# A change to a kernel

A Trainium2 kernel in raw Bass. Each change is traced through the code before it is run; then its result is given, and at the end why.

## The inputs

From the reference program:

~~~python
kernel_name = 'mk_gnn_ffn_d4_gnn_r32_2f7deb'
~~~

The reference program's inputs, by name, type and shape:

~~~text
x: float32 [625, 256]
src: int32 [10000]
dst: int32 [10000]
edge_type_2: int32 [10000]
L0_gnn_W_l: float32 [256, 256]
L0_gnn_W_r: float32 [256, 256]
L0_gnn_b_r: float32 [256]
L0_ffn_ln1_w: float32 [256]
L0_ffn_ln2_w: float32 [256]
L0_ffn_wq: float32 [256, 256]
L0_ffn_wk: float32 [128, 256]
L0_ffn_wv: float32 [128, 256]
L0_ffn_wo: float32 [256, 256]
L0_ffn_router_w: float32 [8, 256]
L0_ffn_w1: float32 [8, 682, 256]
L0_ffn_w2: float32 [8, 256, 682]
L0_ffn_w3: float32 [8, 682, 256]
L1_gnn_W_rel: float32 [2, 256, 256]
L1_gnn_b_rel: float32 [2, 256]
L1_gnn_W_ih: float32 [1024, 256]
L1_gnn_b_ih: float32 [1024]
L1_gnn_b_hh: float32 [1024]
L1_gnn_W1: float32 [128, 256]
L1_gnn_b1: float32 [128]
L1_gnn_W2: float32 [128, 128]
L1_gnn_b2: float32 [128]
L1_gnn_W3: float32 [256, 128]
L1_gnn_b3: float32 [256]
L1_ffn_gamma: float32 [256]
L1_ffn_beta: float32 [256]
L1_ffn_Wr: float32 [256, 8]
L1_ffn_br: float32 [8]
L1_ffn_W1: float32 [8, 256, 512]
L1_ffn_b1: float32 [8, 512]
L1_ffn_W2: float32 [8, 512, 256]
L1_ffn_b2: float32 [8, 256]
L2_gnn_W_u: float32 [8, 256]
L2_gnn_b_u: float32 [8]
L2_gnn_W_v: float32 [8, 256]
L2_ffn_router_w: float32 [8, 256]
L2_ffn_w1: float32 [8, 256, 256]
L2_ffn_b1: float32 [8, 256]
L2_ffn_w2: float32 [8, 256, 256]
L2_ffn_b2: float32 [8, 256]
L3_gnn_dWl1: float32 [3, 256, 256]
L3_gnn_dWr1: float32 [3, 256, 256]
L3_gnn_db1: float32 [3, 256]
L3_gnn_dWl2: float32 [3, 256, 256]
L3_gnn_dWr2: float32 [3, 256, 256]
L3_gnn_db2: float32 [3, 256]
L3_gnn_pool_w: float32 [3, 256]
L3_gnn_uWl1: float32 [2, 256, 256]
L3_gnn_uWr1: float32 [2, 256, 256]
L3_gnn_ub1: float32 [2, 256]
L3_gnn_uWl2: float32 [2, 256, 256]
L3_gnn_uWr2: float32 [2, 256, 256]
L3_gnn_ub2: float32 [2, 256]
L3_ffn_W1: float32 [256, 1024]
L3_ffn_b1: float32 [1024]
L3_ffn_Wg: float32 [1024, 8]
L3_ffn_bg: float32 [8]
L3_ffn_Wd: float32 [8, 1024, 256]
L3_ffn_bd: float32 [8, 256]
~~~

## The kernel

This version passes the check below. Parts that the changes do not touch are left out, as marked.

~~~python
from contextlib import ExitStack
import numpy as np
import concourse.bass as bass
from concourse import mybir
F32 = mybir.dt.float32
BF16 = mybir.dt.bfloat16
F16 = mybir.dt.float16
I32 = mybir.dt.int32
ALU = mybir.AluOpType
ACT = mybir.ActivationFunctionType
AX = mybir.AxisListType
N = 625
D = 256
E = 10000
TP = 125
NT = N // TP
# ... lines 17 to 30 left out
SLOTS = 128
# ... lines 32 to 42 left out
NTH = {L: j for j, L in enumerate(PICKS)}
def rounds(L, i):
    b = i % AHEAD[L]
    earlier = sum(len(range(b, BLOCKS[M], AHEAD[M])) for M in PICKS if M < L and b < AHEAD[M])
# ... lines 47 to 49 left out
    earlier = sum(len(range(b, BLOCKS[M], BUFFERS[M])) for M in BUFFERS if M < L and b < BUFFERS[M])
# ... lines 51 to 55 left out
class Fields:
    def __init__(self, *fields):
        self.at, self.size = {}, 0
        for name, width in fields:
            self.at[name] = (self.size, width)
            self.size += width
    def __call__(self, tensor, name, parts=128):
        a, w = self.at[name]
        return tensor[0:parts, a:a + w]
CONST = Fields(("ident", 128), ("ones", 128), ("iota", 626), ("cos", NT * 64), ("sin", NT * 64),
               ("causal", TP), ("before", TP), ("before8", 64), ("groups", 2 * NG), ("cummean", 3 * 313))
# ... lines 67 to 69 left out
COLS = Fields(("ln1_w", KD), ("ln2_w", KD), ("b_rel", 2 * KD), ("b_ih", 6), ("b_hh", 6), ("g_b1", 1), ("g_b2", 1),
# ... lines 71 to 77 left out
def build(nc, io, out):
    with ExitStack() as ctx:
# ... lines 80 to 83 left out
        const = sb("const", [128, CONST.size])
# ... lines 85 to 92 left out
        X = sb("X", [TP, NT, D])
        XN = sb("XN", [TP, NT, D])
        XWE = sb("XWE", [TP, NT, D + 1])
        ROOT = sb("ROOT", [TP, NT, D])
        XT = sb("XT", [128, KD, N])
        ST = sb("ST", [128, KD, N])
        AT = sb("AT", [TP, NT, N])
        MB = sb("MB", [128, NT * N])
        arena = sb("arena", [128, max(2 * NT * N, WG.size)])
        ring = sb("ring", [128, 2, SLOT0])
        HT = sb("HT", [128, 8 * N])
        col = sb("col", [TP, 256])
# ... lines 105 to 113 left out
        scratch = sb("scratch", [TP, 2 * NT * NX * NX])
# ... lines 115 to 119 left out
        PS = ctx.enter_context(nc.psum_tensor("PS", [128, 8, 512], F32))
        PF = PS[:, :, :].rearrange("p b n -> p (b n)")
        ident = CONST(const, "ident")
        ones = CONST(const, "ones")
# ... lines 124 to 131 left out
        chain = sem("chain")
# ... lines 133 to 141 left out
        scores_full, nmax_ready, probs_ready = sem("scores_full"), sem("nmax_ready"), sem("probs_ready")
        pt_full, pt_copied, y_out_full, y_taken = (sem(x) for x in ("pt_full", "pt_copied", "y_out_full", "y_taken"))
# ... lines 144 to 167 left out
        def view(tensor, at, parts, *shape):
            size = int(np.prod(shape))
            v = tensor[0:parts, at:at + size]
            if len(shape) == 2:
                v = v.rearrange("p (a b) -> p a b", a=shape[0])
            if len(shape) == 3:
                v = v.rearrange("p (a b c) -> p a b c", a=shape[0], b=shape[1])
            return v
        gate64 = view(scratch, 0, TP, 2, NT, NX * NX)
        nodes = view(MB, 0, TP, 3 * ET).bitcast(I32).rearrange("p (a e) -> p a e", a=3)
        nodef = view(MB, 3 * ET, TP, 3, ET)
        iota16 = view(MB, 6 * ET, TP, 313).bitcast(F16)
        src_hot = HT[0:TP, 0:GE * 313].bitcast(BF16).rearrange("p (q n) -> p q n", q=GE)
        dst_hot = HT[0:TP, GE * 313:GE * (313 + TP)].bitcast(BF16).rearrange("p (q n) -> p q n", q=GE)
        inside = view(HT, 2000, TP, NT, ET)
        local = view(HT, 2400, TP, NT, ET)
# ... lines 184 to 194 stand in the diff
        XH = view(HT, 0, TP, NT, NX * 33)
        ex = view(HT, NT * NX * 33, TP, 2, N)
        raw = [view(ring[:, b, :], 1100, TP, NT, N) for b in range(2)]
        turned_h = [view(arena, b * NT * N, TP, NT, N) for b in range(2)]
        sums_t = ROOT[0:33, :, :].rearrange("p t n -> p (t n)")[:, 0:N]
        zz = ST
        vcol = gate[:, 0]
        maskb = view(MB, 0, TP, NT, N)
        wn = col[:, 244:247]
        no_edge = col[:, 240:241]
        XL = {1: view(MB, 0, TP, 3, D), 2: view(MB, 768, TP, 2, D), 3: view(MB, 1280, TP, 1, D)}
        XLT = {1: view(MB, 1536, 128, KD, 313), 2: view(MB, 2162, 128, KD, 157)}
        SKIP = {0: view(ring[:, 0, :], 8 * D, TP, NT, D), 1: view(ring[:, 1, :], 8 * D, TP, 3, D)}
        PT = view(HT, 0, TP, NT, 313)
        BM = view(HT, NT * 313, TP, NT, 313)
        ADJ = {1: view(HT, 2 * NT * 313, TP, 3, 313), 2: view(HT, (2 * NT + 3) * 313, TP, 2, 157)}
# ... lines 211 to 213 left out
        ST2 = view(MB, 0, 128, KD, N)
        scoreb = scratch[:, 0:N]
        v02 = gate[:, 1]
        xt_of = {1: XT, 2: XT}
# ... lines 218 to 231 left out
        chosen = view(MB, 0, TP, 24).bitcast(BF16).rearrange("p (t e) -> p t e", e=NX)
        order = view(MB, 24, TP, NT + 1, NX)
        passed = view(MB, 72, TP, NT + 1, NX, 4)
        full = view(MB, 264, TP, NT + 1, NX)
        ahead8 = view(MB, 312, TP, NX, NX)
        ahead = view(MB, 376, TP, NX)
        skipped = view(MB, 384, TP, NX)
        place = view(MB, 392, TP, NT, NX)
        blk = view(MB, 432, TP, NT, NX)
        blk0 = view(MB, 472, TP, NT, NX)
        where_rows = view(MB, 752, TP, 4 * NT)
        in_block_rows = view(MB, 772, TP, 2 * NT * MOST)
        values_rows = view(MB, 942, TP, 2 * NT * MOST).bitcast(BF16)
        in_slot_rows = view(MB, 1112, TP, 2 * NT * SLOTS // 2).bitcast(BF16)
        ended_rows = view(MB, 1752, 1, (MOST - NX) * NX)
        share = view(MB, 1824, TP, NT)
# ... lines 248 to 250 left out
        xs_rows = {0: view(spare, 2 * NT * D, 128, 4, D), 1: view(spare, 2 * NT * D, 128, 4, D),
                   3: view(HT, 0, 128, 4, HID3)}
        xs = {0: [view(HT, 3 * M0 * SLOTS + b * D, 128, KD, SLOTS) for b in range(2)],
              1: [view(HT, 2 * M1 * SLOTS + b * D, 128, KD, SLOTS) for b in range(2)],
              3: [view(w0, b * HID3, 128, M3, SLOTS) for b in range(2)]}
        ST_flat = ST[:, :, :].rearrange("p k n -> p (k n)")
# ... lines 257 to 263 left out
        hidden_rows = ([view(w1, b * HID3, TP, HID3) for b in range(3)]
                       + [view(XWE[:, :, :].rearrange("p t n -> p (t n)"), 0, TP, HID3), view(MB, 1840, TP, HID3)])
        acted1 = [view(HT, b * M1 * SLOTS, 128, M1, SLOTS) for b in range(2)]
        gated = [view(HT, b * M0 * 128, 128, M0, SLOTS) for b in range(2)]
        swish = view(HT, 2 * M0 * 128, 128, M0, SLOTS)
# ... lines 269 to 271 left out
        def hot(L):
            return MB[0:TP, 512:512 + NT * PICKS[L] * NX].rearrange("p (t k e) -> p t k e", t=NT, k=PICKS[L])
        def picked(L):
            return MB[0:TP, 592:592 + 2 * NT * PICKS[L] * NX].rearrange("p (c t k e) -> p c t k e", c=2, t=NT, k=PICKS[L])
# ... lines 276 to 291 left out
        def _(pe):
# ... lines 293 to 303 left out
            def emptied():
                pe.wait_ge(act_free, n["a"])
                pe.wait_ge(dve_free, n["v"])
            def transposes(src, rows_=N, wait=True):
                ts = tiles(rows_)
                for part in (ts[:4], ts[4:]):
                    if not part:
                        continue
                    banks = dve_bank(), act_bank()
                    for t, c0, c in part:
                        if wait:
                            n["xn"] += 1
                            pe.wait_ge(xn_ready, n["xn"])
                        mm = [pe.transpose(PS[:, banks[k], c0 - part[0][1]:c0 - part[0][1] + c],
                                           src[0:c, t, k * 128:(k + 1) * 128], ident[0:c, 0:c]) for k in range(KD)]
                    mm[0].then_inc(dve_full, 1)
                    mm[1].then_inc(act_full, 1)
# ... lines 321 to 325 left out
            def sage_sums(adj, rows_, adj_tiles=False):
                ts = tiles(rows_)
                emptied()
                for t, c0, c in ts:
# ... lines 330 to 332 left out
                    for s, s0, sc in ts:
                        mm = pe.matmul(PS[0:c, bank, 0:D + 1], adj[0:sc, s, c0:c0 + c], XWE[0:sc, s, :],
# ... lines 335 to 349 left out
            def logits_turned(src_t, w, kk):
# ... lines 351 to 358 left out
                for t, c0, c in tiles(N):
                    mm = pe.transpose(PS[0:TP, bank, t * NX:(t + 1) * NX], combT[:, c0:c0 + c], ident[0:NX, 0:NX])
                mm.then_inc(dve_full, 1)
            def bias2(which):
                pe.wait_ge(comb_ready, which)
                for part in (range(4), range(4, 5)):
                    bank = act_bank()
                    for t in part:
                        mm = pe.transpose(PS[0:NX, bank, (t - part[0]) * TP:(t - part[0] + 1) * TP],
                                          comb[:, t, :], ident[0:TP, 0:TP])
# ... lines 369 to 385 left out
            def edges():
# ... lines 387 to 395 left out
                emptied()
                for t, c0, c in tiles(N):
                    root_tile(dve_bank(), XT, wv(w0, W0, "wl", KD), c0, c).then_inc(dve_full, 1)
                emptied()
                pe.wait_ge(ranges_ready, 1)
                for d in range(NT):
# ... lines 402 to 424 left out
                    for k in range(KD):
                        pe.matmul(PS[0:TP, 5 + d % 3, 0:D], XT[:, k, d * TP:(d + 1) * TP],
# ... lines 427 to 437 left out
            def layer0_attention():
                transposes(ROOT)
                emptied()
                wqkv = wv(w0, W0, "wqkv", KD)
                for t, c0, c in tiles(N):
                    bank = dve_bank()
                    for k in range(KD):
                        mm = pe.matmul(PS[0:c, bank, :], XT[:, k, c0:c0 + c], wqkv[:, k, :],
                                       start=(k == 0), stop=(k == KD - 1))
                    mm.then_inc(dve_full, 1)
                for t, c0, c in tiles(N):
                    pe.wait_ge(rope_ready, t + 1)
                    bank = dve_bank()
                    for k in range(3):
                        mm = pe.transpose(PS[:, bank, k * TP:(k + 1) * TP], qk[:, t, k * 128:(k + 1) * 128],
# ... lines 453 to 512 stand in the diff
                    mm.then_inc(dve_full, 1)
            def places(L):
                bank = dve_bank()
                pe.wait_ge(pattern_ready, 3)
                pe.wait_ge(chosen_ready, NTH[L] + 1)
                pe.matmul(PS[0:TP, bank, 0:(NT + 1) * NX], upper, chosen.rearrange("p t e -> p (t e)"),
                          start=True, stop=False)
                for t in range(NT):
                    later = NT - t
# ... lines 522 to 534 left out
            def turn_rows(L, i):
# ... lines 536 to 539 left out
                for k in range(KD):
                    mm = pe.transpose(PS[:, 7, k * 128:(k + 1) * 128], xs_rows[L][:, i % depth, k * 128:(k + 1) * 128],
                                      ident)
                mm.then_inc(xs_full[L], 1)
            def layer0_moe():
                transposes(ROOT)
                emptied()
                logits(XT, wv(w0, W0, "router", KD), KD)
                places(0)
                slot_table(0)
                emptied()
                def up(i):
# ... lines 552 to 558 left out
                    for bank, ms in enumerate(((0, 1), (2, 3), (4,))):
                        w = len(ms) * SLOTS
                        for j in range(2):
                            for m in ms:
                                at = j * w + (m - ms[0]) * SLOTS
                                for k in range(KD):
                                    mm = pe.matmul(PS[:, bank, at:at + SLOTS], both[:, j, k, m * 128:(m + 1) * 128],
# ... lines 566 to 590 left out
            def moe(L, blocks, floats1):
                hid = HT[:, 0:blocks * N].rearrange("p (m n) -> p m n", m=blocks)
                per = 2 * blocks
                with pe.Fori(0, NX // 2) as i:
                    for b in range(2):
# ... lines 596 to 598 left out
                        for half, (c0, c) in enumerate(HALVES):
# ... lines 600 to 618 left out
            def layer1_gnn():
                transposes(XN)
                emptied()
                w_rel = W1(w1, "w_rel").rearrange("p (r k n) -> p r k n", r=2, k=KD)
                for r in range(2):
                    feature_major(w_rel[:, r], KD, KD, XT)
                    pe.wait_ge(act_free, n["a"])
                    for t, c0, c in tiles(N):
                        bank = dve_bank()
                        root_tile(bank, ST, w_rel[:, r], c0, c).then_inc(dve_full, 1)
# ... lines 629 to 640 left out
                feature_major(wv(w1, W1, "w_ih", KD), KD, 6, ST)
                pe.wait_ge(cell_ready, 2)
                feature_major(wv(w1, W1, "w1", KD), KD, 1, XT)
                pe.wait_ge(act_free, n["a"])
                feature_major(wv(w1, W1, "w2", 1), 1, 1, ST[:, 0:1, :])
                pe.wait_ge(act_free, n["a"])
                for t, c0, c in tiles(N):
                    bank = dve_bank()
                    pe.matmul(PS[0:c, bank, 0:D], ST[:, 1, c0:c0 + c], W1(w1, "w3"), start=True,
                              stop=True).then_inc(dve_full, 1)
                emptied()
# ... lines 652 to 691 left out
            def layer2_gnn():
# ... lines 693 to 709 left out
                steps = NX * NT
# ... lines 711 to 718 left out
                def turn(n_):
                    q, pt = n_ % 2, 4 + 2 * (n_ % 2)
                    pe.wait_ge(gat_exp, n_ + 1)
                    if n_ >= 2:
                        pe.wait_ge(gat_pt, n_ - 1)
                    for s in range(NT):
                        at = pt * 512 + s * 128
                        mm = pe.transpose(PF[0:TP, at:at + TP], ex[:, q, s * TP:(s + 1) * TP], ident[0:TP, 0:TP])
                    mm.then_inc(gat_tr, 1)
                def output(h, sources):
                    if sources[0] == 0:
                        pe.wait_ge(gat_pt, (h + 1) * NT)
                        if h == NX - 1:
                            pe.wait_ge(raw_done, NX * NT)
                        elif h:
                            pe.wait_ge(gat_taken, h)
                    for s in sources:
                        for half, (c0, c) in enumerate(HALVES):
                            mm = pe.matmul(PS[0:33, sums_bank(h) + half, 0:c], XH[:, s, h * 33:(h + 1) * 33],
                                           turned_h[h % 2][:, s, c0:c0 + c], start=(s == 0), stop=(s == NT - 1))
                    if sources[-1] == NT - 1:
                        mm.then_inc(gat_full, 1)
# ... lines 741 to 925 left out
        def _(dve):
            n = {"v": 0, "chain": 0, "norm": 0}
            def link(ins):
                n["chain"] += 1
                ins.then_inc(chain, 1)
                dve.wait_ge(chain, n["chain"])
            def taken(ins):
                ins.then_inc(dve_free, 1)
# ... lines 934 to 943 left out
            def turned(pt):
                return PF[0:TP, pt * 512:pt * 512 + NT * 128].rearrange("p (k n) -> p k n", k=NT)[:, :, 0:TP]
# ... lines 946 to 988 left out
            def take_transposes(dst, rows_=N, scale=None, bias=None):
                ts = tiles(rows_)
                for part in (ts[:4], ts[4:]):
                    if not part:
                        continue
                    c0, c1 = part[0][1], part[-1][1] + part[-1][2]
                    b = bank()
                    if scale is None:
                        taken(dve.tensor_copy(dst[:, 0, c0:c1], PS[:, b, 0:c1 - c0]))
                    elif bias is None:
                        taken(dve.tensor_scalar(dst[:, 0, c0:c1], PS[:, b, 0:c1 - c0], scale[:, 0:1], None, ALU.mult))
                    else:
                        taken(dve.tensor_scalar(dst[:, 0, c0:c1], PS[:, b, 0:c1 - c0], scale[:, 0:1], bias[:, 0:1],
                                                ALU.mult, ALU.add))
# ... lines 1003 to 1012 left out
            def sage(rows_, level, first, finish):
                ts = tiles(rows_)
                rd = 80 + 8 * level
                for t, c0, c in ts:
# ... lines 1017 to 1020 left out
                    ins = dve.scalar_tensor_tensor(ROOT[0:c, t, :], PS[0:c, b, 0:D], col[0:c, rd + t:rd + t + 1],
# ... lines 1022 to 1077 left out
            def mix_rows(L):
                chained()
                for t in range(NT):
                    dve.wait_ge(mixed_in[t], 32 * (NTH[L] + 1))
                    for k in range(PICKS[L]):
                        ins = dve.scalar_tensor_tensor(X[:, t, :], mixed[L][:, t, k, :], mixes(L)[:, t, k:k + 1],
# ... lines 1084 to 1092 left out
            def routing(L):
# ... lines 1094 to 1149 left out
                link(dve.tensor_reduce(ahead, ahead8, AX.X, ALU.add))
                link(dve.scalar_tensor_tensor(skipped, ahead, NX - 1.0, e8, ALU.add, ALU.subtract))
                dve.tensor_tensor(blk0, full[:, 0:NT, :], every(e8), ALU.add)
                link(dve.scalar_tensor_tensor(blk, full[:, 0:NT, :], 1.0, every(skipped), ALU.min, ALU.mult))
                link(dve.tensor_tensor(blk, blk, blk0, ALU.add))
                for c, v in enumerate((place, blk)):
                    ins = dve.tensor_tensor(picked_[:, c], hot_, v.unsqueeze(2).broadcast_to([TP, NT, K, NX]), ALU.mult)
                link(ins)
                link(dve.tensor_reduce(where_, picked_.rearrange("p c t k e -> p c (t k) e"), AX.X, ALU.add))
# ... lines 1159 to 1168 left out
                e1 = CONST(const, "iota", 1)
# ... lines 1170 to 1173 left out
                link(dve.tensor_reduce(spill[:, 0:more], ended(L), AX.X, ALU.add))
                dve.tensor_scalar(spill_i[:, 0:more], spill[:, 0:more], NX - 1.0, None, ALU.min).then_inc(spill_ready, 1)
                b = bank()
                taken(dve.tensor_copy(table[:, 0:2 * blocks], PS[:, b, 0:2 * blocks]))
# ... lines 1178 to 1208 left out
            def edges():
# ... lines 1210 to 1214 left out
                dve.tensor_copy(iota16, CONST(const, "iota", TP))
                dve.memset(XWE[:, :, D:D + 1], 1.0)
# ... lines 1217 to 1222 left out
                for d in range(NT):
                    ins = dve.tensor_scalar(scratch[:, d * ET:(d + 1) * ET], local[:, d, :], 0.0, None, ALU.is_ge)
                link(ins)
                for d in range(NT):
                    dve.scalar_tensor_tensor(inside[:, d, :], local[:, d, :], float(TP),
                                             scratch[:, d * ET:(d + 1) * ET], ALU.is_lt,
                                             ALU.mult).then_inc(inside_ready, 1)
                dve.wait_ge(inside_ready, NT)
                for d in range(NT):
                    ins = dve.scalar_tensor_tensor(local[:, d, :], nodef[:, 2, :], float(TP), local[:, d, :],
                                                   ALU.mult, ALU.add)
                link(ins)
                for d in range(NT):
                    ins = dve.scalar_tensor_tensor(local[:, d, :], local[:, d, :], 1.0, inside[:, d, :],
# ... lines 1237 to 1245 left out
                dve.tensor_reduce(found, PS[0:1, 7, 0:NT * ET].rearrange("p (d g q) -> p d g q", d=NT, q=GE), AX.X,
                                  ALU.add).then_inc(dve_free, 4)
                dve.wait_ge(dve_free, 4)
                take_transposes(XT)
                link(dve.tensor_scalar(found, found, 0.0, None, ALU.is_gt))
                weights = CONST(const, "groups", 1).rearrange("p (a g) -> p a g", a=2)
                for j, v in enumerate((first, last)):
                    link(dve.tensor_tensor(v, found, weights[:, j:j + 1, :].broadcast_to([1, NT, NG]), ALU.mult))
                    link(dve.tensor_reduce(lim[:, j, :], v, AX.X, ALU.max))
# ... lines 1255 to 1281 left out
                dve.wait_ge(adj_copied, NT)
                dve.wait_ge(adj_copied_act, NT)
                for d in range(NT):
                    cut = slice(d * TP, (d + 1) * TP)
                    dve.tensor_tensor(AT[:, :, cut], A0T[:, :, cut], A1T[:, :, cut], ALU.add).then_inc(at_ready, 1)
            def layer0_gnn():
                dve.wait_ge(at_ready, NT)
                dve.wait_ge(root_ready, NT)
                sage(N, 0, True, add_to_x)
# ... lines 1291 to 1296 stand in the diff
                cos = CONST(const, "cos", TP).rearrange("p (t n) -> p t n", t=NT)
                sin = CONST(const, "sin", TP).rearrange("p (t n) -> p t n", t=NT)
                for t in range(NT):
                    b = bank()
                    src = PS[0:TP, b, 0:384].rearrange("p (h n) -> p h n", h=6)
                    r0 = rope[:, 0, :].rearrange("p (h n) -> p h n", h=6)
                    r1 = rope[:, 1, :].rearrange("p (h n) -> p h n", h=6)
                    def per_head(v, n0, n1):
                        return v[:, t, n0:n1].unsqueeze(1).broadcast_to([TP, 6, n1 - n0])
# ... lines 1306 to 1356 stand in the diff
                own_banks()
            def layer0_moe():
                rms_norm()
                dve.tensor_tensor(X[:, :, :], X[:, :, :], XN[:, :, :], ALU.add).then_inc(chain, 1)
                n["chain"] += 1
                take_transposes(XT, scale=COLS(cols, "ln2_w"))
                dve.memset(chosen[:, NT, :], 0.0)
                for b in range(2):
                    dve.memset(gated[b][:, M0 - 1, :], 0.0)
# ... lines 1366 to 1368 left out
                for i in range(BLOCKS[0]):
                    if i >= 2:
                        dve.wait_ge(ys_full[0], i - 1)
                    for bank, ms in enumerate(((0, 1), (2, 3), (4,))):
                        dve.wait_ge(silu_ready, 3 * i + bank + 1)
                        w, m = len(ms) * SLOTS, ms[0]
                        ins = dve.tensor_tensor(gated[i % 2][:, m:m + len(ms), :], swish[:, m:m + len(ms), :],
                                                PS[:, bank, w:2 * w].rearrange("p (m n) -> p m n", n=SLOTS), ALU.mult)
                        if bank == 2:
                            ins = dve.tensor_tensor(gated[i % 2][SPLIT:TAIL0, M0 - 1, :], swish[SPLIT:TAIL0, M0 - 1, :],
# ... lines 1379 to 1386 left out
            def layer1_gnn():
# ... lines 1388 to 1390 left out
                take_transposes(XT)
                for r in range(2):
                    for t in range(NT):
                        b = bank()
                        taken(dve.tensor_tensor(msg[r][:, t, 0:D], PS[0:TP, b, 0:D],
# ... lines 1396 to 1402 left out
                for k in range(KD):
                    dve.wait_ge(cell_tanh, k + 1)
                    dve.tensor_tensor(XT[:, k, :], lstm[:, 4 + k, :], ST2[:, k, :], ALU.mult).then_inc(cell_ready, 1)
                dve.wait_ge(x_biased, 1)
                add_and_measure()
            def layer1_moe():
# ... lines 1409 to 1411 left out
                take_transposes(XT, scale=COLS(cols, "gamma"), bias=COLS(cols, "beta"))
# ... lines 1413 to 1428 left out
                for t in range(NT):
                    b = bank()
                    taken(dve.tensor_tensor(X[:, t, :], X[:, t, :], PS[0:TP, b, 0:D], ALU.add))
                own_banks()
                mix_rows(1)
            def layer2_gnn():
                layer_norm(X, XN, True, measured=True)
                take_transposes(XT)
# ... lines 1437 to 1443 left out
                taken(dve.tensor_copy(vcol, PS[0:TP, b, 0:NT * NX].rearrange("p (t e) -> p t e", t=NT)))
# ... lines 1445 to 1452 left out
                out_h = scratch[:, 0:NT * 32]
                def masked(h, t):
                    if t == 0:
                        dve.wait_ge(u_full, h + 1)
                    dve.tensor_tensor_reduce(raw[h % 2][:, t, :], PF[0:TP, 0:N], maskb[:, t, :],
                                             1.0, -3.0e38, ALU.subtract, ALU.max,
# ... lines 1459 to 1470 left out
                def count_edges(s):
                    h, t, pt = s // NT, s % NT, 4 + 2 * (s % 2)
# ... lines 1473 to 1475 left out
                    dve.tensor_tensor(turned_h[h % 2][:, :, t * TP:(t + 1) * TP], turned(pt),
                                      AT[:, :, t * TP:(t + 1) * TP], ALU.mult).then_inc(gat_pt, 1)
                def normalise(h):
# ... lines 1479 to 1482 left out
                    link(dve.reciprocal(rden, den))
# ... lines 1484 to 1535 left out
            def layer3_gnn():
                layer_norm(X, XN, True, measured=True)
                score = col[:, 168:168 + NT]
                rank = col[:, 176:176 + NT]
                tie = [col[:, 184 + 8 * j:184 + 8 * j + NT] for j in range(2)]
                for i in range(3):
# ... lines 1542 to 1549 left out
                    def dot(t, c):
                        dve.tensor_tensor_reduce(scratch[0:c, (t % 2) * D:(t % 2 + 1) * D], ROOT[0:c, t, :], pw[0:c, :],
                                                 1.0, 0.0, ALU.mult, ALU.add, score[0:c, t:t + 1]).then_inc(chain, 1)
# ... lines 1553 to 1556 left out
                    link(dve.tensor_scalar(score, score, wn[:, i:i + 1], None, ALU.mult))
                    tanh_scores(score, i)
                    for t, c0, c in ts:
                        ins = dve.tensor_scalar(diag[:, t, :], ident[0:TP, 0:TP], score[:, t:t + 1], None, ALU.mult)
                    ins.then_inc(diag_ready, 1)
                    for t, c0, c in ts:
                        ins = dve.tensor_scalar(ROOT[0:c, t, :], ROOT[0:c, t, :], score[0:c, t:t + 1], None, ALU.mult)
                    link(ins)
                    for part in (ts[:4], ts[4:]):
                        if part:
                            c0, c1 = part[0][1], part[-1][1] + part[-1][2]
                            b = bank()
                            taken(dve.tensor_copy(scoreb[:, c0:c1], PS[0:TP, b, 0:c1 - c0]))
                    own_banks()
                    link(dve.memset(tie[0], 0.0))
                    for t, c0, c in ts:
                        dve.tensor_scalar(ST[0:c, 0, c0:rows_], scoreb[0:c, c0:rows_], score[0:c, t:t + 1], 0.0,
                                          ALU.is_gt, ALU.add, accum_out=rank[0:c, t:t + 1])
                        if c0:
                            dve.tensor_scalar(ST[0:c, 0, 0:c0], scoreb[0:c, 0:c0], score[0:c, t:t + 1], 0.0,
                                              ALU.is_ge, ALU.add, accum_out=tie[0][0:c, t:t + 1])
                        link(dve.scalar_tensor_tensor(ST[0:c, 1, 0:c], scoreb[0:c, c0:c0 + c], score[0:c, t:t + 1],
                                                      CONST(const, "before", TP)[0:c, 0:c], ALU.is_equal, ALU.mult,
                                                      accum_out=tie[1][0:c, t:t + 1]))
                    for t, c0, c in ts:
                        ins = dve.tensor_tensor(rank[0:c, t:t + 1], rank[0:c, t:t + 1], tie[0][0:c, t:t + 1], ALU.add)
                    link(ins)
                    for t, c0, c in ts:
                        ins = dve.tensor_tensor(rank[0:c, t:t + 1], rank[0:c, t:t + 1], tie[1][0:c, t:t + 1], ALU.add)
                    link(ins)
                    for t, c0, c in ts:
                        ins = dve.tensor_scalar(PT[0:c, t, 0:kept], CONST(const, "iota", TP)[0:c, 0:kept],
                                                rank[0:c, t:t + 1], None, ALU.is_equal)
                    ins.then_inc(perm_ready, 1)
                    for kt, k0, kc in ks:
                        b = bank()
                        taken(dve.tensor_copy(XL[i + 1][0:kc, kt, :], PS[0:kc, b, 0:D]))
# ... lines 1594 to 1598 left out
                for i in (1, 0):
                    ts = tiles(LEVELS[i])
                    for t, c0, c in ts:
                        skip = SKIP[i][0:c, t, :]
                        if c0 < LEVELS[3 if i else 1]:
                            b = bank()
                            taken(dve.tensor_tensor(skip, PS[0:c, b, 0:D], skip, ALU.add))
                            own_banks()
                        dve.tensor_scalar(ROOT[0:c, t, :], skip, 0.0, None, ALU.max).then_inc(xn_ready, 1)
                    take_transposes(ST, LEVELS[i])
                    if i:
                        for t, c0, c in ts:
                            b = bank()
                            taken(dve.tensor_tensor(XN[0:c, t, :], PS[0:c, b, 0:D],
# ... lines 1613 to 1617 left out
            def layer3_moe():
                dve.memset(chosen[:, NT, :], 0.0)
                layer_norm(X, XN, True, measured=True)
                take_transposes(XT)
# ... lines 1622 to 1635 left out
                for t in range(NT):
                    b = bank()
                    taken(dve.tensor_tensor(X[:, t, :], X[:, t, :], PS[0:TP, b, 0:D], ALU.add))
# ... lines 1639 to 1654 left out
        def _(act):
# ... lines 1656 to 1660 left out
            def take_transposes(dst, rows_=N, scale=None, bias=None):
                ts = tiles(rows_)
                for part in (ts[:4], ts[4:]):
                    if not part:
                        continue
                    c0, c1 = part[0][1], part[-1][1] + part[-1][2]
                    b = bank()
                    act.activation(dst[:, 1, c0:c1], PS[:, b, 0:c1 - c0], ACT.Identity,
                                   scale=1.0 if scale is None else scale[:, 1:2],
                                   bias=0.0 if bias is None else bias[:, 1:2]).then_inc(act_free, 1)
            def take_projected(rows_):
                for t, c0, c in tiles(rows_):
                    b = bank()
                    act.activation(XWE[0:c, t, 0:D], PS[0:c, b, 0:D], ACT.Copy).then_inc(act_free, 1)
            def feature_major(m_blocks, func, dst, bias):
                for m in range(m_blocks):
                    for c0, c in HALVES:
                        b = bank()
                        act.activation(dst(m)[:, c0:c0 + c], PS[:, b, 0:c], func, bias=bias(m)).then_inc(act_free, 1)
            def take_logits(name):
                for c0, c in HALVES:
                    b = bank()
                    act.activation(combT[:, c0:c0 + c], PS[0:NX, b, 0:c], ACT.Identity,
                                   bias=COLS(cols, name, NX)).then_inc(act_free, 1)
            def gating(L):
                act.wait_ge(logit_ready, L + 1)
                act.activation(gate[:, 1], gate[:, 1], ACT.Exp).then_inc(exp_ready, 1)
            def edges():
                take_transposes(XT)
                for d in range(NT):
                    act.wait_ge(adj_full, d + 1)
                    for r in range(2):
                        ins = act.activation(AR[r][:, 0:3, d * TP:(d + 1) * TP], PS[0:TP, 0:3, r * TP:(r + 1) * TP],
                                             ACT.Copy)
                    ins.then_inc(adj_copied_act, 1)
                    act.wait_ge(root_full, d + 1)
# ... lines 1697 to 1714 stand in the diff
                for i in range(BLOCKS[0] + 1):
                    if i < BLOCKS[0]:
                        for bank, ms in enumerate(((0, 1), (2, 3), (4,))):
                            act.wait_ge(pair_full, 3 * i + bank + 1)
                            w, m = len(ms) * SLOTS, ms[0]
                            if i:
                                act.wait_ge(pair_taken, 3 * (i - 1) + bank + 1)
                            ins = act.activation(swish[:, m:m + len(ms), :],
                                                 PS[:, bank, 0:w].rearrange("p (m n) -> p m n", n=SLOTS), ACT.Silu)
                            if bank == 2:
# ... lines 1725 to 1734 left out
            def layer1_gnn():
                take_transposes(XT)
                act.wait_ge(bsum_ready, 1)
                for r in range(2):
                    feature_major(KD, ACT.Relu, lambda m: ST[:, m, :],
                                  lambda m: COLS(cols, "b_rel")[:, r * KD + m:r * KD + m + 1])
                feature_major(KD, ACT.Identity, lambda m: ST[:, m, :], lambda m: 0.0)
                for m in range(6):
                    for c0, c in HALVES:
                        b = bank()
                        act.activation(lstm[:, m, c0:c0 + c], PS[:, b, 0:c], ACT.Tanh if m in (2, 3) else ACT.Sigmoid,
                                       bias=bsum[:, m:m + 1]).then_inc(act_free, 1)
# ... lines 1747 to 1751 left out
                feature_major(1, ACT.Relu, lambda m: ST[:, 0, :], lambda m: COLS(cols, "g_b1"))
                feature_major(1, ACT.Relu, lambda m: ST[:, 1, :], lambda m: COLS(cols, "g_b2"))
            def hidden(L, blocks, at):
                hid = HT[:, 0:blocks * N].rearrange("p (m n) -> p m n", m=blocks)
                act.sem_inc(hid_free[L], 4)
                with act.Fori(0, NX // 2) as i:
                    for b in range(2):
                        for half, (c0, c) in enumerate(HALVES):
                            for m in range(blocks):
                                ch = (b * 2 + half) * blocks + m
                                act.wait_ge(hid_full[L], i * (4 * blocks) + (ch + 1))
                                act.activation(hid[:, m, c0:c0 + c], PS[:, ch % 4, 0:c], ACT.Gelu,
                                               bias=ring[:, b, at + m:at + m + 1]).then_inc(hid_free[L], 1)
# ... lines 1765 to 1768 left out
            def layer1_moe():
                take_transposes(XT, scale=COLS(cols, "gamma"), bias=COLS(cols, "beta"))
                take_logits("l1_br")
                gating(1)
                for i in range(BLOCKS[1]):
                    if i >= 2:
                        act.wait_ge(ys_full[1], i - 1)
                    for m in range(M1):
                        act.wait_ge(act1_full, 2 * i + m // 2 + 1)
                        act.activation(acted1[i % 2][:, m, :],
                                       PS[:, 2 * (i % 2) + m // 2, m % 2 * SLOTS:(m % 2 + 1) * SLOTS], ACT.Gelu,
                                       bias=expert1[i % 7][:, SIZE1 - M1 + m:SIZE1 - M1 + m + 1]).then_inc(act1_taken, 1)
                turn_comb()
            def layer2_gnn():
                for d in range(NT):
                    for c0, c in ((0, 500), (500, 125)):
                        b = bank()
                        act.activation(maskb[:, d, c0:c0 + c], PS[0:TP, b, 0:c], ACT.Relu, scale=NEG,
                                       bias=no_edge).then_inc(act_free, 1)
                take_transposes(XT)
                for c0, c in HALVES:
                    b = bank()
                    act.activation(uT[:, c0:c0 + c], PS[0:NX, b, 0:c], ACT.Identity,
                                   bias=COLS(cols, "b_u", NX)).then_inc(act_free, 1)
                act.wait_ge(v_ready, 1)
                def scaled(s):
# ... lines 1795 to 1798 left out
                    act.activation(zz[0:TP, s % 2, :], raw[h % 2][:, t, :], ACT.Identity, scale=0.2,
                                   bias=v02[:, t, h:h + 1]).then_inc(z02_done, 1)
                def take_sums(h):
# ... lines 1802 to 1804 left out
                    for half, (c0, c) in enumerate(HALVES):
# ... lines 1806 to 1808 left out
                for s in range(NX * NT):
# ... lines 1810 to 1817 left out
                    act.activation(ex[:, s % 2, :], zz[0:TP, s % 2, :], ACT.Exp,
                                   bias=col[:, 200 + 8 * (h % 2) + t:201 + 8 * (h % 2) + t]).then_inc(gat_exp, 1)
                for h in (NX - 2, NX - 1):
                    take_sums(h)
            def layer2_moe():
                take_transposes(XT)
# ... lines 1824 to 1826 left out
            def layer3_gnn():
                for i in range(3):
                    rows_, kept = LEVELS[i], LEVELS[i + 1]
                    take_transposes(XT if i == 0 else XLT[i], rows_)
                    take_projected(rows_)
                    take_transposes(ST, rows_)
# ... lines 1833 to 1836 left out
                    act.activation(col[:, 216:216 + NT], col[:, 216:216 + NT], ACT.Exp,
                                   scale=-2.0).then_inc(tanh_out, 1)
# ... lines 1839 to 1892 left out
        def _(pool):
# ... lines 1894 to 1904 left out
            pool.tensor_tensor(upper, CONST(const, "before", TP), ident[0:TP, 0:TP], ALU.add).then_inc(pattern_ready, 1)
            pool.tensor_copy(ones16, ones[0:TP, 0:TP]).then_inc(pattern_ready, 1)
            pool.iota(number_i[:, 0:1], [[0, 1]], base=1, channel_multiplier=1).then_inc(numbered, 1)
# ... lines 1908 to 1956 left out
        def _(sp):
# ... lines 1958 to 1961 left out
            sp.dma_start(const[:, :], io["const"]).then_inc(const_in, 16)
# ... lines 1963 to 1998 left out
            def rows_out(L):
                copies = flat_rows[L].rearrange("(p t k) d -> p t k d", t=NT, k=2)
                for k in range(2):
                    for p0, p1 in ((0, 120), (120, TP)):
                        sp.dma_start(copies[p0:p1, :, k, :], ROOT[p0:p1, :, :]).then_inc(flat_out, 16)
            def rows_back(L):
# ... lines 2005 to 2007 left out
                for t in range(NT):
                    for p0, p1 in ((0, 120), (120, TP)):
                        sp.dma_start(mixed[L][p0:p1, t], back[p0:p1, t]).then_inc(mixed_in[t], 16)
# ... lines 2011 to 2059 left out
            for t in range(NT):
                sp.wait_ge(act_free, hidden_turned[t])
                for p0, p1 in ((0, 120), (120, TP)):
                    sp.dma_start(hidden_out[p0:p1, t, :], hidden_rows[t][p0:p1, :]).then_inc(flat_out, 16)
# ... lines 2064 to 2070 left out
            for t in range(NT):
                sp.wait_ge(layer_done, t + 1)
                for p0, p1 in ((0, 120), (120, TP)):
                    sp.dma_start(out[p0:p1, t, :], X[p0:p1, t, :]).then_inc(out_done, 16)
# ... lines 2075 to 2164 left out
~~~

## The check

Each version is built for the chip and then run in the instruction-level simulator with its race detector on. The run must end, and the outputs must be finite and agree with the reference within bounds. A version can fail by a data race, a semaphore race, a deadlock, NaN or inf, wrong values, a read of memory that it has not written, or a refusal by the build. The simulator fills memory that was never written with NaN and refuses most reads of bytes that still belong to an earlier tile.

## Change 1, to the kernel above

~~~diff
--- before.py
+++ after.py
@@ -184,11 +184,13 @@
         work = HT[0:1, 2800:2800 + 3 * NT * NG + 4 * NT]
         qkT = view(HT, 0, 128, 3, N)
         probs = view(HT, 3 * N, TP, 2, N)
-        pT = view(HT, 5 * N, TP, 2, NT, TP)
+        pT = [view(HT, 5 * N, TP, NT, 2 * TP), view(ST[:, :, :].rearrange("p k n -> p (k n)"), 0, TP, NT, 2 * TP)]
+        share_inv = view(HT, 7 * N, 128, 2 * TP)
         qk = view(MB, 0, TP, NT, 384)
-        vv = view(MB, NT * 384, TP, NT, 128)
+        vv = view(MB, NT * 384, TP, NT, 3, 64)
+        vv_flat = view(MB, NT * 384, TP, NT, 192)
         rope = view(ROOT[:, :, :].rearrange("p t n -> p (t n)"), 0, TP, 2, 384)
-        attn = XWE
+        ahead_mask = scratch[:, 0:N]
         msg = (XWE, ROOT)
         lstm = view(HT, 0, 128, 6, N)
         uT = combT
@@ -453,60 +455,51 @@
                                           ident[0:TP, 0:TP])
                     mm.then_inc(dve_full, 1)
                 emptied()
-                steps = [(h, t) for h in range(4) for t in range(NT)]
-                def scores(n_):
-                    h, t = steps[n_]
-                    p0, blk, base, keys = 64 * (h // 2), h % 2, (n_ % 2) * 2, (t + 1) * TP
-                    if n_ >= 2:
-                        pe.wait_ge(probs_ready, n_ - 1)
+                steps = [(t, g) for t in range(NT) for g in range(2)]
+                def scores(m, j):
+                    t, g = steps[m]
+                    keys = (t + 1) * TP
+                    if m:
+                        pe.wait_ge(probs_ready, 2 * (m - 1) + j + 1)
                     for c0, c1 in ((0, min(keys, 512)), (512, keys)):
-                        if c1 <= c0:
-                            continue
-                        diag_ = c1 > t * TP
-                        pe.matmul(PF[0:TP, base * 512 + c0:base * 512 + c1],
-                                  qkT[p0:p0 + 64, blk, t * TP:(t + 1) * TP], qkT[p0:p0 + 64, 2, c0:c1],
-                                  start=True, stop=not diag_)
-                        if diag_:
-                            d0 = max(t * TP, c0)
-                            mm = pe.matmul(PF[0:TP, base * 512 + d0:base * 512 + c1], ident[0:TP, 0:TP],
-                                           CONST(const, "causal", TP)[:, d0 - t * TP:c1 - t * TP],
-                                           start=False, stop=True)
+                        if c1 > c0:
+                            mm = pe.matmul(PF[0:TP, j * 1024 + c0:j * 1024 + c1],
+                                           qkT[64 * g:64 * g + 64, j, t * TP:(t + 1) * TP],
+                                           qkT[64 * g:64 * g + 64, 2, c0:c1], start=True, stop=True)
                     mm.then_inc(scores_full, 1)
-                def turn(n_):
-                    h, t = steps[n_]
-                    q, pt = n_ % 2, 4 + 2 * (n_ % 2)
-                    pe.wait_ge(probs_ready, n_ + 1)
-                    if n_ >= 2:
-                        pe.wait_ge(pt_copied, n_ - 1)
-                        pe.wait_ge(y_taken, n_ - 1)
+                def turn(m, j):
+                    t, g = steps[m]
+                    pe.wait_ge(probs_ready, 2 * m + j + 1)
+                    if m:
+                        pe.wait_ge(pt_copied, 2 * (m - 1) + j + 1)
                     for kb in range(t + 1):
-                        at = pt * 512 + kb * 128
-                        mm = pe.transpose(PF[0:TP, at:at + TP], probs[:, q, kb * TP:(kb + 1) * TP],
+                        at = (4 + 2 * j) * 512 + kb * 128
+                        mm = pe.transpose(PF[0:TP, at:at + TP], probs[:, j, kb * TP:(kb + 1) * TP],
                                           ident[0:TP, 0:TP])
                     mm.then_inc(pt_full, 1)
-                def output(n_):
-                    h, t = steps[n_]
-                    q, pt = n_ % 2, 4 + 2 * (n_ % 2)
-                    pe.wait_ge(pt_copied, n_ + 1)
+                def output(m):
+                    t, g = steps[m]
+                    pe.wait_ge(pt_copied, 2 * m + 2)
+                    if m >= 2:
+                        pe.wait_ge(y_taken, m - 1)
                     for kb in range(t + 1):
-                        mm = pe.matmul(PS[0:TP, pt + 1, 256:320], pT[:, q, kb, :],
-                                       vv[:, kb, (h // 2) * 64:(h // 2 + 1) * 64],
-                                       start=(kb == 0), stop=(kb == t))
+                        mm = pe.matmul(PS[:, 5 + 2 * (m % 2), 256:256 + 2 * TP], vv_flat[:, kb, 64 * g:64 * g + 128],
+                                       pT[m % 2][:, kb, :], start=(kb == 0), stop=(kb == t))
                     mm.then_inc(y_out_full, 1)
-                scores(0)
-                for n_ in range(len(steps) + 1):
-                    if n_ + 1 < len(steps):
-                        scores(n_ + 1)
-                    if n_ < len(steps):
-                        turn(n_)
-                    if n_ >= 1:
-                        output(n_ - 1)
-                pe.wait_ge(y_taken, len(steps))
-                transposes(attn, wait=False)
-                emptied()
+                scores(0, 0)
+                scores(0, 1)
+                for m in range(len(steps) + 1):
+                    for j in range(2):
+                        if m < len(steps):
+                            turn(m, j)
+                        if m + 1 < len(steps):
+                            scores(m + 1, j)
+                        if m and j == 0:
+                            output(m - 1)
                 wo = wv(w0, W0, "wo", KD)
                 for t, c0, c in tiles(N):
                     bank = dve_bank()
+                    pe.wait_ge(y_taken, 2 * (t + 1))
                     for k in range(KD):
                         mm = pe.matmul(PS[0:c, bank, 0:D], XT[:, k, c0:c0 + c], wo[:, k, :],
                                        start=(k == 0), stop=(k == KD - 1))
@@ -1291,6 +1284,9 @@
                 chained()
                 link(dve.bn_stats(stats[:, NT - 1, :], X[:, NT - 1, :]))
             def layer0_attention():
+                dve.memset(ahead_mask[:, 0:N - TP], 0.0)
+                dve.tensor_copy(ahead_mask[:, N - TP:N], CONST(const, "causal", TP))
+                dve.memset(vv[:, :, 1, :], 1.0)
                 layer_norm(X, XN, False, measured=True)
                 rms_norm(normalised=True)
                 take_transposes(XT, scale=COLS(cols, "ln1_w"))
@@ -1306,51 +1302,54 @@
                     dve.tensor_tensor(r0, src, per_head(cos, 0, 64), ALU.mult)
                     dve.tensor_tensor(r1[:, :, 0:32], src[:, :, 32:64], per_head(sin, 0, 32), ALU.mult)
                     link(dve.tensor_tensor(r1[:, :, 32:64], src[:, :, 0:32], per_head(sin, 32, 64), ALU.mult))
-                    taken(dve.tensor_copy(vv[:, t, :], PS[0:TP, b, 384:512]))
+                    taken(dve.tensor_copy(vv[:, t, 0:3:2, :], PS[0:TP, b, 384:512].rearrange("p (g n) -> p g n", g=2)))
                     link(dve.tensor_tensor(qk[:, t, :], rope[:, 0, :], rope[:, 1, :], ALU.add))
                     dve.sem_inc(rope_ready, 1)
                 for t in range(NT):
                     b = bank()
                     taken(dve.tensor_copy(qkT[:, :, t * TP:(t + 1) * TP],
                                           PS[:, b, 0:375].rearrange("p (k n) -> p k n", k=3)))
-                steps = [(h, t) for h in range(4) for t in range(NT)]
+                steps = [(t, g) for t in range(NT) for g in range(2)]
                 mx = col[:, 160:162]
                 nmx = col[:, 162:164]
-                rsum = col[:, 164:166]
-                rinv = col[:, 166:168]
-                def row_max(s):
-                    h, t = steps[s]
-                    q, base, keys = s % 2, (s % 2) * 2, (steps[s][1] + 1) * TP
-                    dve.wait_ge(scores_full, s + 1)
-                    link(dve.tensor_reduce(mx[:, q:q + 1], PF[0:TP, base * 512:base * 512 + keys], AX.X, ALU.max))
-                    if s >= 2:
-                        dve.wait_ge(probs_ready, s - 1)
-                    dve.tensor_scalar(nmx[:, q:q + 1], mx[:, q:q + 1], -0.125, None,
-                                      ALU.mult).then_inc(nmax_ready, 1)
-                def take_turned(s):
-                    h, t = steps[s]
-                    q, pt = s % 2, 4 + 2 * (s % 2)
-                    dve.wait_ge(pt_full, s + 1)
-                    if s >= 2:
-                        dve.wait_ge(y_out_full, s - 1)
-                    dve.tensor_copy(pT[:, q, 0:t + 1, :], turned(pt)[:, 0:t + 1, :]).then_inc(pt_copied, 1)
-                def take_output(s):
-                    h, t = steps[s]
-                    q, pt = s % 2, 4 + 2 * (s % 2)
-                    dve.wait_ge(probs_ready, s + 1)
-                    link(dve.reciprocal(rinv[:, q:q + 1], rsum[:, q:q + 1]))
-                    dve.wait_ge(y_out_full, s + 1)
-                    dve.tensor_scalar(attn[:, t, h * 64:(h + 1) * 64], PS[0:TP, pt + 1, 256:320], rinv[:, q:q + 1],
-                                      None, ALU.mult).then_inc(y_taken, 1)
-                row_max(0)
-                for s in range(len(steps) + 1):
-                    if s + 1 < len(steps):
-                        row_max(s + 1)
-                    if s < len(steps):
-                        take_turned(s)
-                    if s >= 1:
-                        take_output(s - 1)
-                take_transposes(XT)
+                def row_max(m, j):
+                    t, g = steps[m]
+                    keys = (t + 1) * TP
+                    dve.wait_ge(scores_full, 2 * m + j + 1)
+                    score = PF[0:TP, j * 1024:j * 1024 + keys]
+                    link(dve.tensor_tensor_reduce(score, score, ahead_mask[:, N - keys:N], 1.0, -3.0e38, ALU.add, ALU.max,
+                                                  mx[:, j:j + 1]))
+                    if m:
+                        dve.wait_ge(probs_ready, 2 * (m - 1) + j + 1)
+                    dve.tensor_scalar(nmx[:, j:j + 1], mx[:, j:j + 1], -0.125, None, ALU.mult).then_inc(nmax_ready, 1)
+                def take_turned(m, j):
+                    t, g = steps[m]
+                    dve.wait_ge(pt_full, 2 * m + j + 1)
+                    if m >= 2:
+                        dve.wait_ge(y_out_full, m - 1)
+                    dve.tensor_copy(pT[m % 2][:, 0:t + 1, j * TP:(j + 1) * TP],
+                                    turned(4 + 2 * j)[:, 0:t + 1, :]).then_inc(pt_copied, 1)
+                def take_output(m):
+                    t, g = steps[m]
+                    at, sums = 64 * g, 64 - 64 * g
+                    y = PS[:, 5 + 2 * (m % 2), 256:256 + 2 * TP]
+                    dve.wait_ge(y_out_full, m + 1)
+                    link(dve.reciprocal(share_inv[at:at + 64, :], y[sums:sums + 64, :]))
+                    for j in range(2):
+                        ins = dve.tensor_tensor(XT[64 * j:64 * j + 64, g, t * TP:(t + 1) * TP],
+                                                y[at:at + 64, j * TP:(j + 1) * TP],
+                                                share_inv[at:at + 64, j * TP:(j + 1) * TP], ALU.mult)
+                    ins.then_inc(y_taken, 1)
+                row_max(0, 0)
+                row_max(0, 1)
+                for m in range(len(steps) + 1):
+                    for j in range(2):
+                        if m < len(steps):
+                            take_turned(m, j)
+                        if m + 1 < len(steps):
+                            row_max(m + 1, j)
+                        if m and j == 0:
+                            take_output(m - 1)
                 for t in range(NT):
                     b = bank()
                     taken(dve.tensor_tensor(XN[:, t, :], XN[:, t, :], PS[0:TP, b, 0:D], ALU.add))
@@ -1697,18 +1696,15 @@
                     act.activation(ROOT[:, d, :], PS[0:TP, 5 + d % 3, 0:D], ACT.Copy).then_inc(root_ready, 1)
             def layer0_attention():
                 take_transposes(XT, scale=COLS(cols, "ln1_w"))
-                rsum = col[:, 164:166]
                 nmx = col[:, 162:164]
-                for s in range(4 * NT):
-                    q, base, keys = s % 2, (s % 2) * 2, (s % NT + 1) * TP
-                    act.wait_ge(nmax_ready, s + 1)
-                    if s >= 2:
-                        act.wait_ge(pt_full, s - 1)
-                        act.wait_ge(y_taken, s - 1)
-                    act.activation(probs[:, q, 0:keys], PF[0:TP, base * 512:base * 512 + keys], ACT.Exp,
-                                   bias=nmx[:, q:q + 1], scale=0.125,
-                                   accum_out=rsum[:, q:q + 1]).then_inc(probs_ready, 1)
-                take_transposes(XT)
+                for m, (t, g) in enumerate([(t, g) for t in range(NT) for g in range(2)]):
+                    keys = (t + 1) * TP
+                    for j in range(2):
+                        act.wait_ge(nmax_ready, 2 * m + j + 1)
+                        if m:
+                            act.wait_ge(pt_full, 2 * (m - 1) + j + 1)
+                        act.activation(probs[:, j, 0:keys], PF[0:TP, j * 1024:j * 1024 + keys], ACT.Exp,
+                                       bias=nmx[:, j:j + 1], scale=0.125).then_inc(probs_ready, 1)
             def layer0_moe():
                 take_transposes(XT, scale=COLS(cols, "ln2_w"))
                 gating(0)
~~~

### Trace

1. Hunks in order.
- Views: `pT` becomes two buffers, one in `HT` (5N..7N) and one over `ST`. `share_inv` is new at `HT` 7N. `vv` widens to `NT, 3, 64` in `MB`, with `vv_flat` over it. `attn` goes and `ahead_mask = scratch[:, 0:N]` arrives.
- PE attention: steps become (t, g) with two heads j. Scores go to banks 2j, 2j+1, transposes to `(4 + 2 * j) * 512`, output to bank `5 + 2 * (m % 2)`. The semaphores are `probs_ready`, `scores_full`, `pt_full`, `pt_copied`, `y_out_full`, `y_taken`. The final `transposes(attn, wait=False)` and its `emptied()` go, and each `wo` tile waits on `y_taken`.
- DVE start: two writes build the mask and a memset sets the ones block.
- DVE attention: `row_max` adds the mask in PSUM, `take_turned` fills `pT`, and `take_output` divides straight into `XT`.
- ACT: two Exps per step, without `accum_out`; its last `take_transposes(XT)` goes.

2. Sizes. N=625, NT=5, TP=125. One `pT` buffer is 5*250=1250 floats, so `HT` holds it at 3125..4375, and `share_inv` takes 4375..4625 of 5000. `ST` has KD*625=1250, an exact fit. `vv` starts at 1920 and takes 960, ending at 2880 of 3125. `scratch` has 2*5*64=640 columns if NX is 8, enough for 625. Whether norm code uses `scratch`, or a transfer uses `ST`, during attention is in left-out lines and cannot be decided.

3. Do the heads keep their meaning? Old h used partitions `64 * (h // 2)` and block `h % 2`, so h=2g+j. Feature h*64 equals 128g+64j, which is `XT[64 * j:64 * j + 64, g, ...]`. For g=0, `vv_flat[:, kb, 0:128]` is [v0, ones]: values land on output rows 0..63 and sums on 64..127. For g=1 the slice 64:192 is [ones, v1], giving sums on 0..63. `at, sums = 64 * g, 64 - 64 * g` matches both cases, and the copy to `vv[:, t, 0:3:2, :]` fills blocks 0 and 2. The sum replaces `rsum` correctly.

4. Mask: for t=0, keys=125 and `ahead_mask[:, 500:625]` is `causal`. For t=4 the slice is all 625, zeros then `causal`. It is added before the 0.125 scale, as the old PE accumulation did.

5. Operands. `tensor_tensor_reduce` has one PSUM input and one SBUF input, with fp32 output to PSUM. The final multiply has `y` from PSUM and `share_inv` from SBUF. The Trainium skill's PSUM page allows VectorE one PSUM tensor input and 4-byte writes, and both instructions keep to that. The output matmul is 128 rows by 250 columns at 256..505, within one bank.

6. Semaphore counts and progress. For m=0, `scores(0,0)` and `scores(0,1)` raise `scores_full` to 2, `row_max` consumes 1 and 2, and Exp raises `probs_ready` to 2. `turn(0,0)` needs 1 and `turn(0,1)` needs 2. For m=5, `scores(5,1)` needs `probs_ready` 10, which is Exp(4,1). `output(9)` needs `pt_copied` 20 and `y_taken` 8, produced by `take_output(7)`. DVE reaches that in its iteration 8 after `y_out_full` 8, which PE issued earlier. No cycle appears.

7. Buffer reuse. `probs[:, j]` is rewritten only after `pt_full` 2(m-1)+j+1. `nmx` is rewritten after the Exp that read it. `pT[m % 2]` is rewritten after `y_out_full` m-1, which is `output(m-2)`. The score banks are rewritten after the Exp of that j. These are closed by the quoted counts.

8. Which waits left with the old code? Old `turn` had `pe.wait_ge(y_taken, n_ - 1)` beside the `pt_copied` wait, and its output shared only its own parity's bank. New `turn(m, j)` waits on `probs_ready` and `pt_copied` alone. Transposes for kb=4 sit at (4+2j)*512+512, which is bank 5 for j=0 and bank 7 for j=1, columns 0..124. They exist only for t=4, hence m=8 and m=9. Output also uses bank 5 (even m) or 7 (odd m). Does another engine use one of those banks at that moment?

9. m=8, j=1. PE order is `turn(8,0)`, `scores(9,0)`, `output(7)` into bank 7, then `turn(8,1)` into banks 6 and 7. `turn(8,1)` needs `probs_ready` 18 and `pt_copied` 16. Exp(8,1) follows `row_max(8,1)`, which DVE issues in iteration 7, before `take_output(7)`. `pt_copied` 16 is `take_turned(7,1)`, also iteration 7. So nothing makes `turn(8,1)` await `take_output(7)`, which reads `PS[:, 7, 256:506]`. PE writes bank 7 while DVE may be reading it.

10. m=9, j=0. `turn(9,0)` writes banks 4 and 5 and raises `pt_full` to 19, releasing DVE's `take_turned(9,0)`, which reads `turned(4)` across bank 5. PE next reaches `output(8)` into bank 5, needing `pt_copied` 18 and `y_taken` 7. The first is `take_turned(8,1)`. The second is `take_output(6)`, done in iteration 7. Neither includes `take_turned(9,0)`, which makes `pt_copied` 19. So a TensorE write and a VectorE read share bank 5 in the same partitions with no order between them.

11. Do disjoint columns save it? The columns are 0..124 against 256..505. The Trainium skill's PSUM page says two engines on one bank and quadrant at the same time raise an error even at disjoint columns. The check's race class includes bank conflicts. Old code put step n-1's output in the other parity's bank from step n's transposes, so it did not meet this.

12. The tail. The first `wo` tile waits for `y_taken` 2, and `turn(9,1)` has already waited for the last Exp, so score banks 0..3 are free. Which bank `dve_bank()` gives is left out. `y_taken` 2(t+1) covers both g of tile t, so the reads of `XT` are ordered.

13. Weighing. Layout, head mapping, softmax sums and counts hold. The fault is unordered use of banks 5 and 7 at t=4, where `output` and the fifth transpose block share a bank with a DVE read. It rests on waits shown in full. The remaining doubt is whether the checker judges by bank or only by bytes, plus hidden uses of `ST` and `scratch`. A PSUM bank conflict is forecast.

Verdict before the run: it fails with a data race (chance of passing: 30 in 100).

### Result

The version failed with a data race.

~~~text
PsumBankConflict: PSUM bank conflict (core 0): PE WRITE(PS) and the earlier DVE READ(PS) both use PSUM bank 5, partitions 64-95, and nothing orders them: the earlier instruction is DVE instruction #444 and engine PE is only synchronized with DVE instructions through #443.
Prior Instruction I-4848 : DVE Reciprocal wait:S[y_out_full]>=7 out=[dt.float32@HT_set+4375:[[5000, 64], [1, 250]]] in=[dt.float32@PS_set+264960:[[4096, 64], [1, 250]]]  update:S[chain]++1
Current Instruction I-777 :  PE Matmult out=[dt.float32@PS_set+2560:[[4096, 125], [1, 125]]] in=[dt.float32@const_set:[[2815, 125], [1, 125]], dt.float32@HT_set+2375:[[5000, 125], [1, 125]]] start_tensor_calc=True stop_tensor_calc=True is_transpose=True tile_size=(128, 128) tile_position=(0, 0)  update:S[pt_full]++1
  Fi
~~~

## Trying a fix

Steps 8 to 10 found the missing orders; the message names the j=0 twin of step 9. HT 2375 is `probs[:, 0]` plus 4 * TP, so I-777 is `turn(8, 0)`, block 4, in bank 5 (PS 2560). DVE I-4848, waiting for `y_out_full` 7, is `take_output(6)`. The PE's `pt_copied` 15 and `probs_ready` 17 come from `take_turned(7, 0)` and from the Exp behind `row_max(8, 0)`, both ahead of that Reciprocal. Dropping the `y_taken` wait from `turn` set it off. At t=4, `turn(m, j)` must follow `take_output(m - 2 + j)`, or `y_taken` m - 1 + j. Step 10's pair also needs `output(8)` to wait for `pt_copied` 19. All eight banks already have a role, so waits serve better than moving a block.

~~~diff
--- before.py
+++ after.py
@@ -473,4 +473,6 @@
                     if m:
                         pe.wait_ge(pt_copied, 2 * (m - 1) + j + 1)
+                    if t == NT - 1:
+                        pe.wait_ge(y_taken, m - 1 + j)
                     for kb in range(t + 1):
                         at = (4 + 2 * j) * 512 + kb * 128
@@ -480,5 +482,5 @@
                 def output(m):
                     t, g = steps[m]
-                    pe.wait_ge(pt_copied, 2 * m + 2)
+                    pe.wait_ge(pt_copied, 2 * m + (3 if m == len(steps) - 2 else 2))
                     if m >= 2:
                         pe.wait_ge(y_taken, m - 1)
~~~

`turn(8, 0)`, `turn(8, 1)`, `turn(9, 0)` and `turn(9, 1)` now wait for `y_taken` 7, 8, 8 and 9. The matching outputs 6, 7, 7 and 8 are issued earlier on the PE, so DVE can reach each count. `output(8)` waits for `take_turned(9, 0)`, which needs only `turn(9, 0)`. No cycle appears. What remains is the bank that `dve_bank()` gives `wo` beside `take_output(9)`, and hidden users of `ST` or `scratch`; passing is likelier than not. Chance of passing: 77 in 100.

The patched version failed with a data race.

~~~text
PsumBankConflict: PSUM bank conflict (core 0): DVE READ(PS) and the earlier PE WRITE(PS) both use PSUM bank 7, partitions 0-31, and nothing orders them: the earlier instruction is PE instruction #752 and engine DVE is only synchronized with PE instructions through #744. Two engines may not access one 2048-byte PSUM bank within the same 32-partition quadrant at the same time, reads included and whether or not their bytes overlap (here partitions 0-124 on PE and 0-63 on DVE): the bank is one single-ported RAM per partition and the hardware does not arbitrate. On trn2 the NEFF runs to completion and NRT reports TRAINIUM_NC_ERROR_TYPE_PSUM_COLLISION (NRT_EXEC_COMPLETED_WITH_ERR, code 1004), a colliding read can return corrupted data and a colliding Activation or DVE write is mostly dropped; measured for every pairing of a PE write, an Activation read or write and a DVE read or write in one block, clean across quadrants and across banks. Order the two with a semaphore wait, or put them on different banks. (neuron-cc's scheduler fences such pairs, in a pass concourse does not run; Tile ser
~~~

### A second try, on top of the first

The first fault is gone; another that it hid shows, in the tail that step 12 left open. The message is cut before its instructions, so the pair is inferred. In bank 7 DVE reads partitions 0-63 only in the Reciprocal of an odd m, whose `sums` is 0. `take_output(7)` now precedes both the fifth-block transposes in bank 7, so the reader is `take_output(9)`, ordered by `y_out_full` 10. PE #744 is then `output(9)`'s last matmul and #752, partitions 0-124, likely a `wo` matmul in bank 7. Tiles 0 to 3 wait for `y_taken` 2 to 8 only; the new `2 * (t + 1)` wait replaced one for all steps. It orders `XT`, not the bank. A tile in bank 7 must wait for all ten; `pt_copied` 20 already puts `take_output(8)` before `output(9)`.

~~~diff
--- before.py
+++ after.py
@@ -502,5 +502,5 @@
                 for t, c0, c in tiles(N):
                     bank = dve_bank()
-                    pe.wait_ge(y_taken, 2 * (t + 1))
+                    pe.wait_ge(y_taken, len(steps) if bank == 7 else 2 * (t + 1))
                     for k in range(KD):
                         mm = pe.matmul(PS[0:c, bank, 0:D], XT[:, k, c0:c0 + c], wo[:, k, :],
~~~

Any `wo` tile in bank 7 now follows `take_output(9)`, which needs only `output(9)`, issued earlier, so no deadlock arises. Banks 4 to 6 are ordered by the `pt_copied` 20 wait in `output(9)`, and banks 0 to 3 by the last Exp, awaited in `turn(9, 1)`. The other tiles keep their per-tile counts for `XT`. What remains is a later user of `ST`, `HT` or the shifted bank rotation in left-out lines, and the wrong-pair inference. Chance of passing: 84 in 100.

The patched version passed the check.

The pass bears out the tail: only the `wo` wait changed, so a tile in bank 7 had raced with `take_output(9)`; that bank was a guess at the left-out `dve_bank()`. The patch cures on paper, not run on a chip. "`turn(m, j)` must follow `take_output(m - 2 + j)`" is false for m=9: `turn(9, 0)` never writes bank 7 and `turn(9, 1)` never writes bank 5. The first of these waits adds nothing, since `turn(8, 1)` already waited for `y_taken` 8; the second, `y_taken` 9, orders `turn(9, 1)` after `take_output(8)` without need. Nor does `take_turned(9, 0)` need only `turn(9, 0)`: it also waits for `y_out_full` 8, from `output(7)`, which the PE issues before `turn(9, 0)`, so there is still no cycle. No run tested the `output(8)` wait alone.

## Why change 1 failed

The deciding rule is in the messages and in the Trainium skill's PSUM page: two engines in one bank and quadrant at once collide, even at disjoint columns. Before the change, `pe.wait_ge(y_taken, n_ - 1)` in the old `turn` and outputs kept in their own step's parity protected these banks. In the tail, `pe.wait_ge(y_taken, len(steps))` stood before any `wo` work; a count that orders the data of `XT` need not reach the last read of a bank. By that page a chip would raise an error, and colliding reads mostly return wrong data, if the accesses overlap in time; not run.

The trace in hindsight. The forecast was right. Steps 8 to 11 decided it and hold: the lost `y_taken` wait, the kb=4 block in banks 5 and 7, and the bank rule. The reported pair comes one turn before the pair of step 9 and was not named, though the cause is the same. The pairs of steps 9 and 10 recount as unordered too; the patched version orders both. The messages settle that the checker judges two engines' accesses to PSUM by bank and 32-partition quadrant and not by bytes. Step 12 rightly ordered the reads of `XT` but left the bank of `dve_bank()` open, where the second fault lay. The pass shows no fault from the uses of `scratch` and `ST` that step 2 left to unprinted lines.

To carry over. When a change regroups pipeline steps and drops or loosens a wait, list for each PSUM bank and 32-partition quadrant every write and read that touches it, including blocks that spill over at the last trip and the first user after the loop. Check that a remaining wait orders each pair of these accesses that comes from two different engines, even at disjoint columns.
